# A change to a kernel

A Trainium2 kernel in raw Bass. Each change is traced through the code before it is run; then its result is given, and at the end why.

## The inputs

From the reference program:

~~~python
kernel_name = 'mk_adj_preln_d1_adj_r2_b2a7dd'
_drawn_inputs = setup_inputs
def setup_inputs(seed: int=0):
    np.random.seed(seed)
    _w = jnp.asarray
    def _rec_inputs():
        import jax
        import jax.numpy as jnp
        _gk = jax.random.key(seed)
        x = 7.22e-05 + 1 * jax.random.normal(jax.random.fold_in(_gk, 1), (4096, 512), jnp.float32)
        _a = jax.random.bernoulli(jax.random.fold_in(_gk, 2), 0.00195312, (4096, 4096))
        _a = jnp.logical_or(_a, jnp.swapaxes(_a, -1, -2))
        _a = jnp.logical_or(_a, jnp.eye(4096, dtype=bool))
        _af = _a.astype(jnp.float32)
        adj = _af
        return (x, adj)
    x, adj = _rec_inputs()
    def _L0_gnn_setup():
        import jax, jax.numpy as jnp
        import numpy as np
        N = 4096
        D = 512
        key = jax.random.key(seed)
        ks = jax.random.split(key, 13)
        w_scale = 1.0 / np.sqrt(D)
        inp = {'query': jax.random.normal(ks[0], (N, D), dtype=jnp.float32), 'key': jax.random.normal(ks[1], (N, D), dtype=jnp.float32), 'value': jax.random.normal(ks[2], (N, D), dtype=jnp.float32), 'adj_matrix': jax.random.randint(ks[3], (N, N), 0, 2).astype(jnp.float32), 'Wq': jax.random.normal(ks[4], (D, D), dtype=jnp.float32) * w_scale, 'bq': jax.random.normal(ks[5], (D,), dtype=jnp.float32) * 0.01, 'Wk': jax.random.normal(ks[6], (D, D), dtype=jnp.float32) * w_scale, 'bk': jax.random.normal(ks[7], (D,), dtype=jnp.float32) * 0.01, 'Wv': jax.random.normal(ks[8], (D, D), dtype=jnp.float32) * w_scale, 'bv': jax.random.normal(ks[9], (D,), dtype=jnp.float32) * 0.01, 'Wm': jax.random.normal(ks[10], (D, D), dtype=jnp.float32) * w_scale, 'bm': jax.random.normal(ks[11], (D,), dtype=jnp.float32) * 0.01}
        return inp
    _L0_gnn_all = _L0_gnn_setup()
    _L0_gnn_in = {k: v for k, v in _L0_gnn_all.items() if k in ('key', 'value', 'Wq', 'bq', 'Wk', 'bk', 'Wv', 'bv', 'Wm', 'bm')}
    del _L0_gnn_all
    return {'x': x, 'adj': adj, 'L0_gnn_key': _L0_gnn_in['key'], 'L0_gnn_value': _L0_gnn_in['value'], 'L0_gnn_Wq': _L0_gnn_in['Wq'], 'L0_gnn_bq': _L0_gnn_in['bq'], 'L0_gnn_Wk': _L0_gnn_in['Wk'], 'L0_gnn_bk': _L0_gnn_in['bk'], 'L0_gnn_Wv': _L0_gnn_in['Wv'], 'L0_gnn_bv': _L0_gnn_in['bv'], 'L0_gnn_Wm': _L0_gnn_in['Wm'], 'L0_gnn_bm': _L0_gnn_in['bm']}
def setup_inputs(seed=0):
    import zlib
    import numpy as np
    out = dict(_drawn_inputs(seed))
    spreads = {}
    factors = {'L0_gnn_bq': 64.0, 'L0_gnn_bk': 64.0, 'L0_gnn_bv': 6.089, 'L0_gnn_bm': 5.69}
    for name, (base, spread) in spreads.items():
        noise = np.random.default_rng([zlib.crc32(name.encode()), seed]).standard_normal(out[name].shape)
        drawn = base * np.exp(spread * noise) if base else spread * noise
        out[name] = jnp.asarray(drawn.astype(out[name].dtype))
    for name, factor in factors.items():
        out[name] = (out[name] * factor).astype(out[name].dtype)
    return out
~~~

## The kernel

This version passes the check below. Parts that the changes do not touch are left out, as marked.

~~~python
import concourse.bass as bass
from concourse import mybir
from contextlib import ExitStack
def adjacency_attention(nc, x, adj, key, value, Wq, bq, Wk, bk, Wv, bv, Wm, bm, out):
    fp32 = mybir.dt.float32
    fp16 = mybir.dt.float16
    bf16 = mybir.dt.bfloat16
    i32 = mybir.dt.int32
    ALU = mybir.AluOpType
    ACT = mybir.ActivationFunctionType
    X = mybir.AxisListType.X
    ABSMAX = bass.bass_isa.ReduceOp.absmax
# ... lines 13 to 16 left out
    CW = 512
    CM = CW // P
    NC = M // CW
    NB = N // P
    STEPS = NB * NC
    PASS = 2 * NC
    NPASS = STEPS // PASS
    LAG_P = 9
    LAG_V = 11
    NPAIR = NC // 2
# ... lines 27 to 31 left out
    PSCALE = 16384.0
# ... lines 33 to 35 left out
    with ctx:
        def sb(name, shape, dt=fp32):
# ... lines 38 to 50 left out
        qT = sb("qT", [P, 2, 2, ND, P], fp16)
        pT = sb("pT", [P, 2, 2, CM, P], fp16)
        ph = sb("ph", [P, 2, CW], fp16)
        row = sb("row", [P, 2, D], fp16)
        drop = sb("drop", [P, CW])
# ... lines 56 to 59 left out
        early = sb("early", [P, CW // 2])
# ... lines 61 to 78 left out
        OWN = 3
        unit = sb("unit", [P, OWN, NPAIR])
# ... lines 81 to 88 left out
        S = [bank("S0"), bank("S1")]
# ... lines 90 to 110 left out
        ROUND = {0: [W[0], O[0], O[1], S[0]], 1: [W[0], O[0], O[1], S[0]], 2: [W[0], O[0], O[1], S[1]]}
        B_BANKS = [M1, W[0], O[1], M0]
        def bank_of(n):
            if FILLS[n] == "B":
                return B_BANKS[n - FILLS.index("B")]
# ... lines 116 to 138 left out
        def k_pair(g, half, s, n=1):
            at = (g * 2 + half) * ND * CW + s * CW
            return Kbuf[:, :].bitcast(fp16)[:, at:at + n * CW]
# ... lines 142 to 151 left out
            at = (2 * j + half) * D
            return Vbuf[:, :].bitcast(fp16)[:, at:at + D]
        FIRST_ORDER, SECOND_ORDER = [0, 1, 5, 7, 4, 3, 6, 2], [4, 2, 5, 3, 6, 0, 7, 1]
        FIRST_PROBS, SECOND_PROBS = [2, 3, 4, 5, 6, 7, 0, 1], [6, 7, 2, 3, 0, 1, 4, 5]
# ... lines 156 to 167 stand in the diff
            return (FIRST_ORDER if j % PASS < NC else SECOND_ORDER)[j % NC]
        def probs_group_at(i, j):
            if isinstance(i, int) and i + j // PASS <= 0:
                return j % NC
            return (FIRST_PROBS if j % PASS < NC else SECOND_PROBS)[j % NC]
        def tile_of(i, j):
            return z_slot(j // NC % 2, group_at(i, j))
        def probs_of(i, u):
            return z_slot(u // NC % 2, probs_group_at(i, u))
        def ring(q, h, s):
            at = UNIT * 2 * ND * CW + (q * 4 + h * 2 + s) * CW
            return Kbuf[:, :].bitcast(fp16)[:, at:at + CW]
        def ring_slot(q):
            at = UNIT * 2 * ND * CW + q * 4 * CW
            return Kbuf[:, :].bitcast(fp16)[:, at:at + 4 * CW]
        def z_slot(p, g):
            return Zbuf[:, p, g * CW:(g + 1) * CW]
# ... lines 185 to 187 left out
        mixes = Zbuf[:, 0, 2 * CW:4 * CW]
        qS = ring_slot(MIX_Q).rearrange("p (h s n) -> p h s n", h=2, s=2 * ND)
        XF = M0
        LATE = [W[0], S[0], S[1]]
        CHAIN = {"T1": 3, "T2": 2, "T4": 2, "T3": 3}
        PIECES = [(w, t, s) for w in range(NU) for s in range(2) for t in CHAIN]
        HEAD = {1: (1, 2, 3, 4, 4, 5), 2: (8, 9, 10, 11, 11, 12), 3: (14, 15, 16, 17, 17, 18),
                4: (21, 22, 23, 24, 24, 25), 5: (29, 30, 31, 32, 32, 33), 6: (37, 38, 39, 40, None, 41)}
        def chain_before(m):
            return sum(CHAIN[t] for _, t, _ in PIECES[:m])
# ... lines 198 to 256 left out
        scores_done = sem("scores_done")
        z1_ready = sem("z1_ready")
        abs_ready = sem("abs_ready")
        drop_ready = sem("drop_ready")
# ... lines 261 to 264 left out
        pT_in = [sem(f"pT_in{s}") for s in range(2)]
        pT_spare = [sem(f"pT_spare{s}") for s in range(2)]
        last_row, last_T, last_hi, last_lo = sem("last_row"), sem("last_T"), sem("last_hi"), sem("last_lo")
        p_hi = sem("p_hi")
        p_lo = sem("p_lo")
        pv_done = sem("pv_done")
        split_seen, slot_seen = sem("split_seen"), sem("slot_seen")
# ... lines 272 to 275 left out
        kb_stored, kt_stored = sem("kb_stored"), sem("kt_stored")
        kept_in, kr_in = sem("kept_in"), {q: sem(f"kr_in{q}") for q in RING_Q}
        x_step, kt_hi, kt_lo = sem("x_step"), sem("kt_hi"), sem("kt_lo")
        s_steps, s_made, s_hi, s_ready = sem("s_steps"), sem("s_made"), sem("s_hi"), sem("s_ready")
        p1_mm, unit_mm, p1_ready, mixed, y_ready = sem("p1_mm"), sem("unit_mm"), sem("p1_ready"), sem("mixed"), sem("y_ready")
# ... lines 281 to 285 left out
        def wait(eng, s, v):
            if not (isinstance(v, int) and v <= 0):
                eng.wait_ge(s, v)
        class Step:
            def __init__(self, i, j):
                self.t, self.j, self.c, self.p = PASS * i + j, j, j % NC, (j // NC) % 2
                self.b = 2 * i + j // NC
                fixed = isinstance(i, int)
                t, b = (self.t, self.b) if fixed else (PASS + j, 2 + j // NC)
                late = fixed and i > 0
                self.has_scores = not late or t < STEPS
                self.has_max = t >= 1 and (not late or t - 1 < STEPS)
                self.has_P = t >= LAG_P and (not late or t - LAG_P < STEPS)
                self.has_V = t >= LAG_V and (not late or t - LAG_V < STEPS)
                self.i = i
                def row_at(stage, steady):
                    if fixed and self.t < 42:
                        found = [n + 1 for n in HEAD if HEAD[n][stage] == self.t]
# ... lines 304 to 313 stand in the diff
                self.halves_q = row_at(5, j in (0, NC + 1))
                self.has_next = not late or b + 1 < NB
                self.has_exp = b >= 1 and (not late or b - 1 < NB)
                self.has_out = b >= 2 and (not late or b - 2 < NB)
                self.more_adj = not late or t + ADJ_SLOTS < STEPS
                self.more_x = self.halves_q is not None and (not late or self.halves_q < NB)
                self.pair = NPAIR * 2 * i + (j - LAG_P) // 2
                self.p_turn = PASS // 2 * i + (j - LAG_P + 1) // 2
                self.p_before = PASS // 2 * i + (j - LAG_P) // 2
                self.v_turn = PASS // 2 * i + (j - LAG_V) // 2
                self.g = group_at(i, j)
                self.in_slot = NC * (j // NC) + (self.g if fixed and i == 1 else (FIRST_PROBS, SECOND_PROBS)[j // NC].index(self.g))
                self.strassen = self.has_scores and (not fixed or i >= TWO_FROM)
                self.three = self.strassen and NU > 2 and (not fixed or i >= THREE_FROM)
                order = list(range(NU if self.three else 2)) if self.strassen else []
                firsts = {g: (w, n) for w in order for n, g in enumerate(UNITS[w])}
# ... lines 330 to 335 stand in the diff
                if self.unit is not None:
                    self.count = self.before + order.index(self.w)
                    lates = [n for n in range(NC, j) if group_at(i, n) in seconds]
                    self.y_before = 3 * self.before + (order.index(self.w) if j < NC else len(order) + len(lates))
                self.prefetch = self.strassen and (not fixed or i < NPASS - 1)
                self.making = self.t - MAKE_STEP if fixed and MAKE_STEP - 1 <= self.t < MAKE_STEP + 2 * len(PIECES) else None
                self.adj_n = (PASS // ADJ_SLOTS) * i + j // ADJ_SLOTS
        def factor_at(s, what):
            if s.three:
                found = {**KEPT_TWO, **KEPT_THREE}.get((s.w, what))
                turns, passes, loads = TURNS_THREE, s.i - THREE_FROM, {q: (THREE_FROM - TWO_FROM) * len(TURNS_TWO[q]) for q in RING_Q}
            else:
                found = KEPT_TWO.get((s.w, what))
                turns, passes, loads = TURNS_TWO, s.nth, {q: 0 for q in RING_Q}
            if found is not None:
                return found, None
            q = next(q for q in RING_Q if (s.w, what) in turns[q])
            return q, 16 * (loads[q] + len(turns[q]) * passes + turns[q].index((s.w, what)) + 1)
# ... lines 354 to 360 left out
        def second(s):
            u = s.j - LAG_P
            return u % 2 == 1 and not (isinstance(s.t, int) and s.t - LAG_P < SECOND_ROW)
        def spare(u):
            return isinstance(u, int) and u >= STEPS - NC and u // 2 % 2 == 0
        def spares(u):
            return sum(spare(k) for k in range(u % 2, u, 2)) if isinstance(u, int) else 0
        def slot_of(u, turn):
            if spare(u):
                return adjb[:, turn, :].bitcast(fp16).rearrange("p (h m n) -> p h m n", h=2, m=CM)
            return pT[:, turn, :, :, :]
        def landed(eng, u, turn, before):
            if spare(u):
                wait(eng, pT_spare[turn], 16 * (spares(u) + before))
            else:
                wait(eng, pT_in[turn], 16 * (u // 2 - spares(u) + before))
        def own(t, b):
            return isinstance(t, int) and b < OWN
        def unit_of(t, b, p, k):
            return unit[:, b, k:k + 1] if own(t, b) else common[:, 3, k:k + 1]
# ... lines 381 to 385 left out
        def rows_p(s):
            if spare(s.t - LAG_P):
                return qT[:, (s.j - LAG_P) % 2, :, :, :].rearrange("p h s n -> p h (s n)")
            return osb[:, :].bitcast(fp16).rearrange("p (h n) -> p h n", h=2) if second(s) else ph[:, :, :]
        def run(engine, step):
            for i in range(FIRST):
                for j in range(PASS):
                    step(Step(i, j))
            with engine.Fori(FIRST, NPASS - 1) as i:
                for j in range(PASS):
                    step(Step(i, j))
            for j in range(PASS):
# ... lines 398 to 402 left out
        def _(sp):
            def load_adj(b, c, slot):
                sp.dma_start(adjb[:, slot, :], adj[bass.ds(b * P, P), c * CW:(c + 1) * CW])\
# ... lines 406 to 418 left out
            def load_factor(what, q):
                sp.dma_start(ring_slot(q), kt[FACTORS.index(what), :, :]).then_inc(kr_in[q] if q in kr_in else kept_in, 16)
            def h_T(s):
                wait(sp, h_split, s.turned - 1)
                sp.sem_inc(split_seen, 1)
                wait(sp, outp_done, s.turned - 4)
                sp.sem_inc(slot_seen, 1)
# ... lines 426 to 431 left out
            sp.dma_start(Wm_sb, Wm.rearrange("(k p) d -> p k d", p=P)).then_inc(m_in, 16)
            sp.dma_start(Wv_sb, Wv.rearrange("(p k) d -> p k d", k=ND)).then_inc(wv_in, 16)
            load_values([0, 1])
# ... lines 435 to 476 stand in the diff
                        dst = kt[FACTORS.index((w, t)), :, :].rearrange("p (h s n) -> p h s n", h=2, s=2)
                        sp.wait_ge(kt_lo, s.making + 1)
                        sp.dma_start(dst[:, :, part, half * 256:(half + 1) * 256], tb[:, :, :]).then_inc(kt_stored, 16)
                if s.c == 4 and s.has_out and not last_out(s):
                    wait(sp, o_split, s.b - 1)
                    sp.sem_inc(split_seen, 1)
                    if s.has_next:
                        wait(sp, qp_done, s.b + 2)
                        sp.sem_inc(slot_seen, 1)
                    sp.dma_start_transpose(ho[:, :, :, :].rearrange("p h s n -> p (h s) n"), rows).then_inc(o_in, 16)
                if s.halves_q is not None:
                    wait(sp, q_split, s.halves_q - 1)
                    sp.sem_inc(split_seen, 1)
                    wait(sp, scores_done, NC * (s.halves_q - 2))
                    sp.sem_inc(slot_seen, 1)
                    sp.dma_start_transpose(qT[:, 1 - s.p, :, :, :].rearrange("p h s n -> p (h s) n"), rows).then_inc(q_in, 16)
# ... lines 493 to 503 left out
                if s.making is not None:
                    if s.making in range(1, 2 * 3 * NU, 2):
                        w, k = divmod(s.making // 2, 3)
                        factor, g, at = (("B11", UNITS[w][0], 0), ("B21", UNITS[w][0], 2), ("B22", UNITS[w][1], 2))[k]
                        raw = Kbuf[:, :].bitcast(fp16)[:, g * 2 * ND * CW:(g + 1) * 2 * ND * CW]\
                            .rearrange("p (h n) -> p h n", h=2)[:, :, at * CW:(at + 2) * CW]
                        sp.dma_start(kt[FACTORS.index((w, factor)), :, :].rearrange("p (h n) -> p h n", h=2), raw).then_inc(kb_stored, 16)
                if isinstance(s.t, int) and s.t in (43, 44, 45, 48):
                    k = (43, 44, 45, 48).index(s.t)
                    if k == 0:
                        sp.wait_ge(kb_stored, 16 * 3 * NU)
                        sp.wait_ge(x_step, chain_before(8))
                        sp.wait_ge(scores_done, 43)
                    sp.wait_ge(kt_stored, 16 * (28 if k == 3 else 16))
                    load_factor(list(KEPT_TWO)[k], k)
                if isinstance(s.t, int) and s.t in (49, 50):
# ... lines 520 to 526 stand in the diff
                    sp.wait_ge(kb_stored, 16 * 3 * NU)
                    sp.wait_ge(scores_done, s.t)
                    what = list(KEPT_THREE)[s.j - 10]
                    load_factor(what, KEPT_THREE[what])
# ... lines 531 to 542 left out
        def _(pool):
# ... lines 544 to 548 left out
            def identity(nth):
                pool.memset(ident[:, :], 0.0).then_inc(ident_ready, 1)
                pool.wait_ge(ident_ready, 2 * nth - 1)
# ... lines 552 to 588 left out
            def first_row_units(k):
# ... lines 590 to 592 left out
                nc.gpsimd.tensor_scalar(unit[:, 0, k:k + 1], kst[:, 5, k:k + 1], qfirst[:, 2:3], None, ALU.mult)
# ... lines 594 to 627 left out
            def row_mixes(i):
                nth = i - TWO_FROM
                for p, full in enumerate(FULLS):
                    hi, lo = [qT[:, p, h, :, :].rearrange("p s n -> p (s n)") for h in range(2)]
                    wait(pool, q_in, 16 * (2 * i + p))
                    wait(pool, p_lo, PASS * (i - 1) + NC - 2)
# ... lines 634 to 636 left out
                wait(pool, p_lo, PASS * (i - 1) + NC)
                wait(pool, s_steps, 3 * nth + 2)
                nc.gpsimd.tensor_tensor(s1, a21, a22, ALU.add).then_inc(s_steps, 1)
                wait(pool, s_steps, 3 * nth + 3)
                nc.gpsimd.tensor_tensor(s2, s1, a11, ALU.subtract).then_inc(s_made, 1)
                wait(pool, s_made, 2 * nth + 1)
                nc.gpsimd.tensor_tensor(s4, a12, s2, ALU.subtract)
                nc.gpsimd.tensor_tensor(s3, a11, a21, ALU.subtract).then_inc(s_made, 1)
            def step(s):
# ... lines 646 to 682 left out
                if isinstance(s.t, int) and s.t == STEPS - PASS:
                    pool.wait_ge(kt_stored, 16 * 2 * len(PIECES))
# ... lines 685 to 692 left out
        def _(pe):
# ... lines 694 to 734 left out
            def bank_of_next():
                before = last_in_bank(fill)
                if before is not None:
                    by_act = read_by_act(before)
                    pe.wait_ge(start_act if by_act else start_dve, reads(before, by_act))
# ... lines 740 to 792 left out
            def unread(n):
                for _ in range(n):
                    nc.tensor.matmul(S[1][:, 0:P], ident[:, :], ident[:, :], start=True, stop=True)
# ... lines 796 to 814 left out
            sum_over_partitions(S[1][:, :], sum_q).then_inc(aside_mm, 1)
# ... lines 816 to 835 left out
            def landed_factor(s, what):
                q, loads = factor_at(s, what)
                if loads is not None:
                    wait(pe, kr_in[q], loads)
                return q
            def unit_product(ps, lhs, q, start):
                for f in range(2):
                    last = split_product(ps[:, :], [lhs[:, h, f, :] for h in range(2)], [ring(q, h, f) for h in range(2)],
                                         start and f == 0, f == 1, added=not start)
                return last
            def step(s):
                if s.has_scores:
# ... lines 848 to 853 left out
                    if s.unit is None:
                        wait(pe, z1_ready, s.t - 1)
                        for f in range(ND):
                            last = split_product(S[s.j % 2][:, :], [qT[:, s.p, h, f, :] for h in range(2)],
                                                 [k_pair(s.g, h, f) for h in range(2)], f == 0, f == ND - 1)
                        last.then_inc(scores_done, 1)
# ... lines 860 to 866 stand in the diff
                        unit_product(W[0], qS[:, :, 2:4, :], factor_at(s, "T2")[0], True).then_inc(unit_mm, 1)
                        unit_product(S[s.j % 2], qS[:, :, 0:2, :], landed_factor(s, "T1"), True).then_inc(unit_mm, 1)
                    elif s.unit == 2:
                        wait(pe, z1_ready, s.t - 1)
                        unit_product(LATE[s.w], qS[:, :, 4:6, :], landed_factor(s, "T3"), True).then_inc(scores_done, 1)
                    else:
                        wait(pe, z1_ready, s.t - 1)
                        unit_product(LATE[s.w], qT[:, 1, :, 2:4, :], landed_factor(s, "T4"), False).then_inc(scores_done, 1)
# ... lines 875 to 898 left out
                if s.has_V:
                    jw = s.j - LAG_V
                    if isinstance(s.t, int) and s.t - LAG_V >= STEPS - NC:
                        landed(pe, s.t - LAG_V, jw % 2, 1)
                    else:
                        wait(pe, pT_in[jw % 2], 16 * (s.v_turn + 1))
                    if jw % NC == 0:
                        wait(pe, o_split, s.b - 2)
                        if isinstance(s.t, int) and s.t < LAG_V + PASS:
# ... lines 908 to 913 left out
                    for m in range(CM):
                        if s.unit == 0 and m == CM - 1:
                            wait(pe, p1_ready, s.count + 1)
                            unit_product(S[s.j % 2], qT[:, 0, :, 2:4, :], landed_factor(s, "B21"), False).then_inc(scores_done, 1)
                        if s.unit == 1 and m == CM - 1:
                            wait(pe, mixed, 2 * s.count + 2)
                            wait(pe, s_ready, 2 * s.nth + 2)
                            unit_product(S[s.j % 2], qS[:, :, 6:8, :], landed_factor(s, "B22"), False).then_inc(scores_done, 1)
                        tile = probs_group_at(s.i, jw) * CM + m
                        last = split_product(O[(jw // NC) % 2][:, :], [slot_of(s.t - LAG_V, jw % 2)[:, h, m, :] for h in range(2)],
                                             [v_pair(tile, h) for h in range(2)],
                                             jw % NC == 0 and m == 0, jw % NC == NC - 1 and m == CM - 1)
                    last.then_inc(pv_done, 1)
                if s.projected is not None:
                    if isinstance(s.t, int) and s.t < NC:
                        pe.wait_ge(k_small, 4 * NPAIR)
                    elif isinstance(s.t, int) and s.t < PASS:
                        pe.wait_ge(start_dve, reads(FILLS.index("B"), False))
                    project_q(s.projected, s.projected - 4)
                if s.c == 3 and s.has_out and last_out(s):
                    pe.wait_ge(ident_ready, 4)
                    pe.wait_ge(kt_lo, 2 * len(PIECES))
# ... lines 936 to 960 left out
        def _(act):
            for n, b in enumerate((bq, bk, bv)):
                act.dma_start(bias_rows[n:n + 1, :], b.rearrange("(a d) -> a d", a=1)).then_inc(b_in, 16)
            def h_T(n, out_before):
                wait(act, xT_done, n)
                wait(act, outp_done, out_before)
                nc.scalar.activation(ho[:, 0, :, :].rearrange("p s n -> p (s n)"), M0[:, :], ACT.Copy).then_inc(h_hi, 1)
            def q_high(n, p):
                wait(act, qTp_done, n)
                nc.scalar.activation(qT[:, p, 0, :, :].rearrange("p s n -> p (s n)"), M0[:, :], ACT.Copy).then_inc(q_hi, 1)
            fill = 0
            def high_of(dst, scale):
                nonlocal fill
                act.wait_ge(start_mm, fill + 1)
                nc.scalar.activation(dst, bank_of(fill)[:, :], ACT.Copy, scale=scale).then_inc(start_hi, 1)
                fill += 1
            def high_of_pair(dst, scale):
                nonlocal fill
                nc.scalar.activation(dst, pair_of_banks(fill), ACT.Copy, scale=scale).then_inc(start_hi, 2)
# ... lines 980 to 989 left out
            def square_key(g, nth):
                act.wait_ge(k_in[g], 16)
                if nth > 0:
                    act.wait_ge(k_sum, nth)
# ... lines 994 to 996 left out
            def weights_transposed():
                nonlocal fill
                act.wait_ge(k_sum, NC)
                for k in range(0, ND, 2):
                    act.wait_ge(start_mm, fill + 2)
                    nc.scalar.activation(WmT[:, k:k + 2, :].rearrange("p k d -> p (k d)"), pair_of_banks(fill), ACT.Copy).then_inc(start_act, 2)
# ... lines 1003 to 1012 left out
            def high_b_of(k):
                nonlocal fill
                nc.scalar.activation(B_sb[:, 0, k, :], bank_of(fill)[:, :], ACT.Copy, scale=b_scale).then_inc(start_hi, 1)
# ... lines 1016 to 1024 left out
            nc.scalar.activation(qbias[:, :], S[1][:, :], ACT.Copy).then_inc(aside_read, 1)
            act.wait_ge(aside_mm, 2)
            nc.scalar.activation(qk, once, ACT.Copy).then_inc(aside_read, 1)
# ... lines 1028 to 1049 left out
            def value_high(j):
# ... lines 1051 to 1054 left out
                if by_pool(j):
                    act.wait_ge(v_scaled, sum(by_pool(k) for k in range(j + 1)))
                    nc.scalar.activation(v_pair(j, 0), v_stage(j), ACT.Copy).then_inc(v_hi, 1)
                else:
                    nc.scalar.activation(v_pair(j, 0), v_stage(j), ACT.Copy, scale=v_scale).then_inc(v_hi, 1)
            def step(s):
                if s.unit == 0:
                    wait(act, p1_mm, s.count + 1)
                    wait(act, p_lo, PASS * (s.i - 1) + NC + SECOND_PROBS.index(U_SLOTS[s.w]) + 1)
                    nc.scalar.activation(SUM_U[s.w], S[s.j % 2][:, :], ACT.Copy).then_inc(p1_ready, 1)
                if s.has_P:
                    u = s.j - LAG_P
                    if u % 2 == 0:
                        wait(act, exp_done, s.pair + 1)
                    if isinstance(s.t, int) and s.t - LAG_P < SECOND_ROW:
                        wait(act, pT_in[1 - u % 2], 16 * s.p_turn)
                    elif isinstance(s.t, int) and s.t - LAG_P >= STEPS - NC:
                        landed(act, s.t - LAG_P, u % 2, 0)
                    else:
                        wait(act, pT_in[u % 2], 16 * s.p_before)
                    if isinstance(s.t, int) and s.t - LAG_P == SECOND_ROW:
                        in_pairs(act, M // P - 1)
                    nc.scalar.activation(rows_p(s)[:, 0, :], probs_of(s.i, u), ACT.Copy, scale=PSCALE).then_inc(p_hi, 1)
                if s.making is not None and s.making >= 0:
                    half = s.making % 2
                    act.wait_ge(x_step, chain_before(s.making // 2 + 1))
                    wait(act, kt_stored, 16 * s.making)
                    nc.scalar.activation(tb[:, 0, :], XF[:, half * 256:(half + 1) * 256], ACT.Copy).then_inc(kt_hi, 1)
                if isinstance(s.t, int):
# ... lines 1084 to 1086 left out
                        key_high(s.t + FIRST_KEYS)
                    if s.t == B_OUT[0]:
                        high_b(True)
                    if s.t == B_OUT[1]:
# ... lines 1091 to 1096 stand in the diff
                    nc.scalar.activation(drop[:, :], tile_of(s.i, s.j), ACT.Abs).then_inc(abs_ready, 1)
                if s.c % 2 == 0 and s.has_exp:
                    k, pp = probs_group_at(s.i, s.j - NC) // 2, 1 - s.p
                    if s.c == 0:
                        wait(act, smax_ready, s.b)
# ... lines 1102 to 1114 stand in the diff
                    wait(act, xn_ready, s.halves_h)
                    wait(act, rstd_ready, s.halves_h)
                    wait(act, q_in, 16 * (s.halves_h - 2))
                    wait(act, o_in, 16 * (s.halves_h - 4))
                    nc.scalar.activation(row[:, 0, :], xq[:, :], ACT.Copy, scale=rstd[:, 2:3]).then_inc(h_hi, 1)
                if s.c == 3 and s.has_out and last_out(s):
                    act.wait_ge(outp_done, NB - 1)
                    for h in range(2):
                        act.wait_ge(last_T, h + 1)
                        nc.scalar.activation(ho[:, 0, 2 * h:2 * h + 2, :].rearrange("p s n -> p (s n)"), (M0, W[0])[h][:, 0:256],
                                             ACT.Copy).then_inc(last_hi, 1)
                if s.c == 3 and s.has_out and not last_out(s):
                    wait(act, rsum_ready, 3 * (s.b - 1))
                    wait(act, pv_done, NC * (s.b - 1))
                    wait(act, q_in, 16 * (s.b + 1) if s.has_next else 16 * (NB - 1))
                    nc.scalar.activation(row[:, 0, :], O[s.p][:, :], ACT.Copy, scale=rsum[:, 2:3]).then_inc(o_hi, 1)
                if s.halves_q is not None:
# ... lines 1132 to 1136 left out
                    nc.scalar.activation(row[:, 0, :], xq[:, :], ACT.Copy).then_inc(q_hi, 1)
# ... lines 1138 to 1147 left out
        def _(dve):
# ... lines 1149 to 1153 left out
            def normalise(n):
                wait(dve, stats_ready, n)
                nc.vector.tensor_scalar(xq[:, :], xq[:, :], mv[:, 0:1], 0.0, ALU.subtract, ALU.max).then_inc(xn_ready, 1)
# ... lines 1157 to 1188 left out
            def row_units(n, p, a, b, before):
# ... lines 1190 to 1195 left out
                nc.vector.tensor_scalar(unit[:, n - 1, a:b], kst[:, 5, a:b], qst[:, 2:3], None, ALU.mult)
                nc.vector.tensor_scalar(rs[:, p, 0, a:b], kst[:, 3, a:b], qst[:, 3:4], None, ALU.mult).then_inc(units_ready, 1)
                wait(dve, units_ready, before + 1)
# ... lines 1199 to 1202 left out
            def h_low(n):
                wait(dve, h_hi, n)
                nc.vector.scalar_tensor_tensor(out=ho[:, 1, :, :].rearrange("p s n -> p (s n)"), in0=M0[:, :], scalar=1.0,
                                               in1=ho[:, 0, :, :].rearrange("p s n -> p (s n)"),
                                               op0=ALU.mult, op1=ALU.subtract).then_inc(hT_ready, 1)
            def q_low(n, p):
                wait(dve, q_hi, n)
                nc.vector.tensor_tensor(qT[:, p, 1, :, :].rearrange("p s n -> p (s n)"), M0[:, :],
                                        qT[:, p, 0, :, :].rearrange("p s n -> p (s n)"), ALU.subtract).then_inc(q_ready, 1)
# ... lines 1212 to 1262 left out
            def low_of(high, low, scale):
                nonlocal fill
                dve.wait_ge(start_hi, sum(f != "Wm^T" for f in FILLS[:fill + 1]))
                nc.vector.scalar_tensor_tensor(out=low, in0=bank_of(fill)[:, :], scalar=scale, in1=high,
                                               op0=ALU.mult, op1=ALU.subtract).then_inc(start_dve, 1)
                fill += 1
            def low_of_pair(high, low, scale):
                nonlocal fill
                dve.wait_ge(start_hi, sum(f != "Wm^T" for f in FILLS[:fill + 2]))
                nc.vector.scalar_tensor_tensor(out=low, in0=pair_of_banks(fill), scalar=scale, in1=high,
                                               op0=ALU.mult, op1=ALU.subtract).then_inc(start_dve, 2)
# ... lines 1274 to 1284 left out
            nc.vector.tensor_copy(early[:, P:P + 3 * ND].rearrange("p (b k) -> p k b", b=3),
# ... lines 1286 to 1344 left out
            def value_low(j):
                if not by_pool(j):
                    dve.wait_ge(v_hi, j + 1)
                    nc.vector.scalar_tensor_tensor(out=v_pair(j, 1), in0=v_stage(j), scalar=v_scale,
                                                   in1=v_pair(j, 0), op0=ALU.mult, op1=ALU.subtract).then_inc(v_ready, 1)
            def make_factor(m):
                w, t, f = PIECES[m]
                b11, b12, b21, b22 = [[k_pair(g, h, f + at) for h in range(2)] for at in (0, 2) for g in UNITS[w]]
                terms = {"T1": [(b12[0], b11[0], ALU.subtract), (None, b12[1], ALU.add), (None, b11[1], ALU.subtract)],
                         "T2": [(b22[0], None, ALU.subtract), (None, b22[1], ALU.add)],
                         "T4": [(b21[0], None, ALU.subtract), (None, b21[1], ALU.add)],
                         "T3": [(b22[0], b12[0], ALU.subtract), (None, b22[1], ALU.add), (None, b12[1], ALU.subtract)]}
                wait(dve, kt_lo, 2 * m)
                for k, (first, second, op) in enumerate(terms[t]):
                    wait(dve, x_step, chain_before(m) + k)
                    nc.vector.tensor_tensor(XF[:, :], XF[:, :] if first is None else first,
                                            XF[:, :] if second is None else second, op).then_inc(x_step, 1)
            def low_of_mixes(s, k):
# ... lines 1363 to 1368 stand in the diff
                        wait(dve, drop_ready, s.t)
                    q, c = (s.j - 1) // NC % 2, group_at(s.i, s.j - 1)
                    last = tile_of(s.i, s.j - 1)
# ... lines 1372 to 1374 left out
                    if s.c == 0:
                        wait(dve, cmax_ready, s.t)
                        if own(s.t, s.b - 1):
# ... lines 1378 to 1381 left out
                            nc.vector.tensor_tensor(smx[:, q, 0:NPAIR], smx[:, q, 0:NPAIR], unit[:, s.b - 1, :], ALU.mult).then_inc(rowmax_ready, 1)
# ... lines 1383 to 1388 left out
                            nc.vector.tensor_tensor(smx[:, q, 0:NC], cmx[:, q, :], minus8[:, :], ALU.mult).then_inc(rowmax_ready, 1)
                            wait(dve, rowmax_ready, s.b + 2 * OWN)
                            nc.vector.tensor_reduce(smx[:, q, NC + 1:NC + 2], smx[:, q, 0:NC], X, ALU.min).then_inc(smax_ready, 1)
# ... lines 1392 to 1397 stand in the diff
                    nc.vector.tensor_tensor(SUM_U[s.w], W[0][:, :], SUM_U[s.w], ALU.add).then_inc(mixed, 1)
                    wait(dve, unit_mm, 2 * s.count + 2)
                    wait(dve, drop_ready, s.t)
# ... lines 1401 to 1407 stand in the diff
                    elif s.c == 0:
                        wait(dve, units_ready, s.b + 1 if not (isinstance(s.b, int) and s.b == 0) else 0)
                    if isinstance(s.t, int) and NC <= s.t < NC + ND:
# ... lines 1411 to 1414 left out
                    wait(dve, scores_done, s.t + 1)
                    wait(dve, adj_in[s.j % ADJ_SLOTS], 16 * (s.adj_n + 1))
                    wait(dve, p_lo, s.t - PASS - s.j + s.in_slot + 1)
                    wait(dve, drop_ready, s.t)
                    shift = rs[:, r, 3, s.g // 2:s.g // 2 + 1]
                    if not s.unit:
                        nc.vector.scalar_tensor_tensor(out=z, in0=S[s.j % 2][:, :], scalar=shift,
                                                       in1=adjb[:, s.j % ADJ_SLOTS, :], op0=ALU.add, op1=ALU.mult)\
                            .then_inc(z1_ready, 1)
                    else:
                        late = LATE[s.w]
                        bank, other = ((S[s.j % 2], SUM_U[s.w]), (late, SUM_W[s.w]), (late, SUM_U[s.w]))[s.unit - 1]
                        wait(dve, mixed, 2 * s.count + 2)
                        nc.vector.scalar_tensor_tensor(out=z, in0=bank[:, :], scalar=shift, in1=other,
# ... lines 1429 to 1435 stand in the diff
                        widest("K2", 1).then_inc(wide_done, 1)
                    if s.t == 1:
                        key_scales("K2")
                    if s.t == 3:
                        key_scales("K3")
                    if s.t == VB_LARGEST:
                        dve.wait_ge(v_sum, len(V_PARTS))
# ... lines 1443 to 1453 stand in the diff
                    nc.vector.tensor_tensor(tb[:, 1, :], XF[:, half * 256:(half + 1) * 256], tb[:, 0, :], ALU.subtract).then_inc(kt_lo, 1)
                if isinstance(s.t, int) and s.t < NC - FIRST_KEYS:
                    key_low(s.t + FIRST_KEYS)
# ... lines 1457 to 1469 left out
                    value_low(j)
                if s.has_scores:
                    wait(dve, abs_ready, s.t + 1)
                    if s.stats is not None:
# ... lines 1474 to 1481 stand in the diff
                if isinstance(s.t, int) and s.t == B_OUT[1]:
                    low_of_pair(*[B_sb[:, h, 2:4, :].rearrange("p k d -> p (k d)") for h in range(2)], b_scale)
                for j in v_tiles(s, 1):
# ... lines 1485 to 1499 left out
                if s.stats is not None:
                    mean_var()
                if s.halves_h is not None:
                    normalise(s.halves_h)
                if s.making is not None and s.making % 2 == 1 and s.making < 2 * len(PIECES) - 2:
                    make_factor((s.making + 1) // 2)
                if s.c == 3 and s.has_out:
# ... lines 1507 to 1510 left out
                    nc.vector.tensor_scalar(rsum[:, 1:2], rsum[:, 0:1], PSCALE, None, ALU.mult).then_inc(rsum_ready, 1)
                    wait(dve, rsum_ready, 3 * o + 2)
                    nc.vector.reciprocal(rsum[:, 2:3], rsum[:, 1:2]).then_inc(rsum_ready, 1)
                    if last_out(s):
                        dve.wait_ge(rsum_ready, 3 * NB)
                        dve.wait_ge(pv_done, STEPS)
# ... lines 1517 to 1519 left out
                        for h in range(2):
                            dve.wait_ge(last_hi, h + 1)
                            nc.vector.tensor_tensor(ho[:, 1, 2 * h:2 * h + 2, :].rearrange("p s n -> p (s n)"), (M0, W[0])[h][:, 0:256],
                                                    ho[:, 0, 2 * h:2 * h + 2, :].rearrange("p s n -> p (s n)"), ALU.subtract)\
                                .then_inc(last_lo, 1)
                    else:
                        wait(dve, o_hi, o + 1)
                        nc.vector.scalar_tensor_tensor(out=row[:, 1, :], in0=O[q][:, :], scalar=rsum[:, 2:3], in1=row[:, 0, :],
                                                       op0=ALU.mult, op1=ALU.subtract).then_inc(o_split, 1)
                if s.halves_h is not None:
                    wait(dve, h_hi, s.halves_h)
                    wait(dve, rstd_ready, s.halves_h)
                    nc.vector.scalar_tensor_tensor(out=row[:, 1, :], in0=xq[:, :], scalar=rstd[:, 2:3], in1=row[:, 0, :],
                                                   op0=ALU.mult, op1=ALU.subtract).then_inc(h_split, 1)
# ... lines 1534 to 1541 left out
                if s.halves_q is not None:
                    wait(dve, q_hi, s.halves_q)
                    nc.vector.tensor_tensor(row[:, 1, :], xq[:, :], row[:, 0, :], ALU.subtract).then_inc(q_split, 1)
# ... lines 1545 to 1573 left out
    for i, (shape, dtype) in enumerate(_OUTS):
# ... lines 1575 to 1579 left out
~~~

## The check

Each version is built for the chip and then run in the instruction-level simulator with its race detector on. The run must end, and the outputs must be finite and agree with the reference within bounds. A version can fail by a data race, a semaphore race, a deadlock, NaN or inf, wrong values, a read of memory that it has not written, or a refusal by the build. The simulator fills memory that was never written with NaN and refuses most reads of bytes that still belong to an earlier tile.

## Change 1, to the kernel above

~~~diff
--- before.py
+++ after.py
@@ -156,12 +156,12 @@
         UNIT, NU, MAKE_STEP, FIRST = 4, len(UNITS), 19, 4
         TWO_FROM, THREE_FROM = 3, 5
         RING_Q, MIX_Q = (4, 5, 6), 7
-        KEPT_TWO = {(0, "B11"): 0, (0, "T2"): 1, (1, "B11"): 2, (1, "T2"): 3}
-        KEPT_THREE = {(2, "B11"): -4, (2, "T2"): -3, (2, "B21"): -2, (1, "B22"): -1}
-        TURNS_TWO = {4: [(0, "B21"), (0, "B22"), (1, "B22"), (0, "T4"), (1, "T4")], 5: [(1, "B21"), (1, "T1"), (0, "T3")],
-                     6: [(0, "T1"), (1, "T3")]}
-        TURNS_THREE = {4: [(0, "B21"), (0, "B22"), (2, "B22"), (0, "T4"), (1, "T4")], 5: [(1, "B21"), (1, "T1"), (0, "T3"), (2, "T4")],
-                       6: [(0, "T1"), (2, "T1"), (2, "T3"), (1, "T3")]}
+        KEPT_TWO = {(0, "T2"): 0, (0, "T3"): 1, (0, "T4"): 2, (1, "T2"): 3}
+        KEPT_THREE = {(2, "T2"): -4, (2, "T3"): -3, (2, "T4"): -2, (1, "T3"): -1}
+        TURNS_TWO = {4: [(0, "B11"), (1, "B21"), (1, "T1"), (1, "T4")], 5: [(0, "B21"), (0, "T1"), (1, "B22")],
+                     6: [(1, "B11"), (0, "B22"), (1, "T3")]}
+        TURNS_THREE = {4: [(0, "B11"), (1, "B21"), (2, "B11"), (1, "B22"), (1, "T4")],
+                       5: [(0, "B21"), (0, "T1"), (2, "B21"), (2, "T1")], 6: [(1, "B11"), (0, "B22"), (1, "T1"), (2, "B22")]}
         def group_at(i, j):
             if isinstance(i, int) and i + j // PASS <= 0:
                 return j % NC
@@ -304,10 +304,10 @@
                         return found[0] if found else None
                     if not steady:
                         return None
-                    n = self.b + (3 if self.c >= 5 else 2)
+                    n = self.b + (3 if self.c >= 5 or stage == 0 else 2)
                     return n if not late or n <= NB else None
-                self.stats = row_at(0, self.c == 5)
-                self.halves_h = row_at(1, self.c == 6)
+                self.stats = row_at(0, j in (NC // 2, NC + 5))
+                self.halves_h = row_at(1, j in (NC // 2 + 1, NC + 6))
                 self.turned = row_at(2, self.c == 7)
                 self.projected = row_at(3, self.c == 7)
                 self.scaled = row_at(4, j in (0, NC + 4))
@@ -330,6 +330,7 @@
                 seconds = {g: (w, 3 - n) for w in order for n, g in enumerate(UNITS[w])}
                 self.w, self.unit = (firsts if j < NC else seconds).get(group_at(i, j), (0, None))
                 self.nth = i - TWO_FROM
+                self.early = self.strassen and 2 <= j < NC
                 self.before = 0
                 if self.strassen:
                     self.before = len(order) * (i - THREE_FROM) + 2 * (THREE_FROM - TWO_FROM)
@@ -435,42 +436,50 @@
             sp.wait_ge(dot_done, 1)
             sp.dma_start(xq[:, :], x[P:2 * P, :]).then_inc(x_in, 16)
             sp.dma_start(obias[:, :], bm.partition_broadcast(P)).then_inc(bm_in, 16)
-            FACTOR_STEPS = {3: ((0, "B22"), 4), 4: ((1, "T1"), 5), 5: ((2, "B22"), 4), 8: ((0, "T4"), 4), 9: ((2, "T4"), 5),
-                            10: ((1, "T3"), 6), 11: ((1, "T4"), 4), 12: ((1, "B21"), 5), 13: ((0, "T1"), 6), 15: ((0, "B21"), 4)}
+            AHEAD = {12: ((1, "T4"), 4), 13: ((0, "B21"), 5), 14: ((1, "B11"), 6), 15: ((0, "B11"), 4)}
+            STARTS_TWO = {3: ((0, "T1"), 5), 4: ((1, "T1"), 4), 5: ((1, "T3"), 6), **AHEAD}
+            STARTS_THREE = {3: ((0, "T1"), 5), 4: ((2, "B11"), 4), 5: ((1, "T1"), 6), 6: ((2, "T1"), 5), **AHEAD}
+            INNER_TWO = {2: ((1, "B21"), 4), 3: ((0, "B22"), 6), 4: ((1, "B22"), 5)}
+            INNER_THREE = {2: ((1, "B21"), 4), 3: ((0, "B22"), 6), 4: ((2, "B21"), 5), 5: ((1, "B22"), 4), 6: ((2, "B22"), 6)}
+            def load_probs(s):
+                u = s.j - LAG_P
+                wait(sp, p_lo, s.t - LAG_P + 1)
+                sp.sem_inc(split_seen, 1)
+                turn = s.t - LAG_P
+                if not isinstance(s.t, int) or turn < STEPS - NC:
+                    wait(sp, pv_done, s.t - LAG_P - 1)
+                elif turn >= STEPS - NC + 2:
+                    wait(sp, pv_done, turn - 3)
+                sp.sem_inc(slot_seen, 1)
+                sp.dma_start_transpose(slot_of(turn, u % 2).rearrange("p h m n -> p (h m) n"),
+                                       rows_p(s).rearrange("p h n -> p (h n)"))\
+                    .then_inc(pT_spare[u % 2] if spare(turn) else pT_in[u % 2], 16)
             def step(s):
                 rows = row[:, :, :].rearrange("p h d -> p (h d)")
                 if s.turned is not None and not (isinstance(s.t, int) and s.t < PASS):
                     h_T(s)
-                if s.strassen and s.j in FACTOR_STEPS:
-                    what, q = FACTOR_STEPS[s.j]
-                    what = (1, "B22") if what == (2, "B22") and not s.three else what
-                    if (s.three or what[0] < 2) and (s.prefetch or s.j < 12):
-                        sp.wait_ge(kt_stored, 16 * (2 * len(PIECES) if s.three else 32))
-                        wait(sp, scores_done, s.t)
-                        load_factor(what, q)
+                starts = STARTS_THREE if s.three else STARTS_TWO
+                if s.strassen and s.j in starts and (s.prefetch or s.j < 13):
+                    sp.wait_ge(kt_stored, 16 * (2 * len(PIECES) if s.three else 32))
+                    wait(sp, scores_done, s.t)
+                    load_factor(*starts[s.j])
+                if s.early:
+                    load_probs(s)
+                    inner = INNER_THREE if s.three else INNER_TWO
+                    if s.j in inner:
+                        if s.j == 4 or s.j == 6:
+                            wait(sp, unit_mm, 2 * s.before + s.j - 2)
+                        else:
+                            wait(sp, p1_mm, s.before + {2: 1, 3: 2, 5: 3}[s.j])
+                        load_factor(*inner[s.j])
                 if s.has_scores and s.more_adj:
                     wait(sp, z1_ready, s.t + 1)
                     sp.sem_inc(slot_seen, 1)
                     load_adj(s.b + (s.c + ADJ_SLOTS) // NC, group_at(s.i, s.j + ADJ_SLOTS), s.j % ADJ_SLOTS)
                 if s.turned is not None and isinstance(s.t, int) and s.t < PASS:
                     h_T(s)
-                if s.has_P:
-                    u = s.j - LAG_P
-                    wait(sp, p_lo, s.t - LAG_P + 1)
-                    sp.sem_inc(split_seen, 1)
-                    turn = s.t - LAG_P
-                    if not isinstance(s.t, int) or turn < STEPS - NC:
-                        wait(sp, pv_done, s.t - LAG_P - 1)
-                    elif turn >= STEPS - NC + 2:
-                        wait(sp, pv_done, turn - 3)
-                    sp.sem_inc(slot_seen, 1)
-                    sp.dma_start_transpose(slot_of(turn, u % 2).rearrange("p h m n -> p (h m) n"),
-                                           rows_p(s).rearrange("p h n -> p (h n)"))\
-                        .then_inc(pT_spare[u % 2] if spare(turn) else pT_in[u % 2], 16)
-                if s.three and s.j in (4, 7) or s.strassen and s.j == 6:
-                    w = (4, 6, 7).index(s.j)
-                    wait(sp, unit_mm, 2 * s.before + 2 * w + 2)
-                    load_factor(((2, "T1"), (0, "T3"), (2, "T3"))[w], (6, 5, 6)[w])
+                if s.has_P and not s.early:
+                    load_probs(s)
                 if s.making is not None:
                     if s.making >= 0:
                         (w, t, part), half = PIECES[s.making // 2], s.making % 2
@@ -520,7 +529,7 @@
                     if s.t == 49:
                         sp.wait_ge(x_step, chain_before(16))
                         sp.wait_ge(scores_done, 47)
-                    for what, q in ([((0, "B21"), 4), ((0, "T1"), 6)], [((1, "B21"), 5)])[s.t - 49]:
+                    for what, q in ([((0, "B11"), 4), ((0, "B21"), 5)], [((1, "B11"), 6)])[s.t - 49]:
                         load_factor(what, q)
                 if isinstance(s.t, int) and s.i == THREE_FROM - 1 and 10 <= s.j < 14:
                     sp.wait_ge(kt_stored, 16 * 2 * len(PIECES))
@@ -860,7 +869,7 @@
                     elif s.unit == 0:
                         wait(pe, z1_ready, s.t - 1)
                         pe.wait_ge(kept_in, 16 * (8 if s.three else 4))
-                        unit_product(S[s.j % 2], qT[:, 0, :, 0:2, :], factor_at(s, "B11")[0], True).then_inc(p1_mm, 1)
+                        unit_product(S[s.j % 2], qT[:, 0, :, 0:2, :], landed_factor(s, "B11"), True).then_inc(p1_mm, 1)
                     elif s.unit == 1:
                         wait(pe, z1_ready, s.t - 1)
                         wait(pe, s_ready, 2 * s.nth + 1)
@@ -1091,6 +1100,13 @@
                         high_b(False)
                 for j in v_tiles(s, 0):
                     value_high(j)
+                if s.strassen and s.j == 2:
+                    act.wait_ge(x_step, chain_before(16))
+                    wait(act, scores_done, PASS * s.i)
+                    for k in range(2):
+                        wait(act, s_made, 2 * s.nth + k + 1)
+                        nc.scalar.activation(qS[:, 0, 4 * k:4 * k + 4, :].rearrange("p s n -> p (s n)"), mixes[:, k * CW:(k + 1) * CW], ACT.Copy)\
+                            .then_inc(s_hi, 1)
                 if s.has_scores:
                     wait(act, z1_ready, s.t + 1)
                     wait(act, cmax_ready, s.t)
@@ -1102,13 +1118,6 @@
                     at = Zbuf[:, pp, 2 * k * CW:2 * (k + 1) * CW]
                     nc.scalar.activation(at, at, ACT.Exp, bias=smx[:, pp, NC + 1:NC + 2], scale=unit_of(s.t, s.b - 1, pp, k),
                                          accum_out=psums[:, pp, k:k + 1]).then_inc(exp_done, 1)
-                if s.strassen and s.j == 2:
-                    act.wait_ge(x_step, chain_before(16))
-                    wait(act, scores_done, PASS * s.i)
-                    for k in range(2):
-                        wait(act, s_made, 2 * s.nth + k + 1)
-                        nc.scalar.activation(qS[:, 0, 4 * k:4 * k + 4, :].rearrange("p s n -> p (s n)"), mixes[:, k * CW:(k + 1) * CW], ACT.Copy)\
-                            .then_inc(s_hi, 1)
                 for j in v_tiles(s, 1):
                     value_high(j)
                 if s.halves_h is not None:
@@ -1363,6 +1372,11 @@
                 wait(dve, s_hi, 2 * s.nth + k + 1)
                 high, low = [qS[:, h, 4 * k:4 * k + 4, :].rearrange("p s n -> p (s n)") for h in range(2)]
                 nc.vector.tensor_tensor(low, mixes[:, k * CW:(k + 1) * CW], high, ALU.subtract).then_inc(s_ready, 1)
+            def probs_low(s):
+                u = s.j - LAG_P
+                wait(dve, p_hi, s.t - LAG_P + 1)
+                nc.vector.scalar_tensor_tensor(out=rows_p(s)[:, 1, :], in0=probs_of(s.i, u), scalar=PSCALE,
+                                               in1=rows_p(s)[:, 0, :], op0=ALU.mult, op1=ALU.subtract).then_inc(p_lo, 1)
             def tile_max(s):
                 if s.has_max:
                     if not s.has_scores:
@@ -1392,6 +1406,9 @@
             def step(s):
                 r = s.p
                 z = tile_of(s.i, s.j)
+                if s.strassen and s.j == 3:
+                    for k in range(2):
+                        low_of_mixes(s, k)
                 if s.unit == 1:
                     wait(dve, p1_ready, s.count + 1)
                     wait(dve, unit_mm, 2 * s.count + 1)
@@ -1401,7 +1418,9 @@
                     wait(dve, p_lo, PASS * (s.i - 1) + NC + SECOND_PROBS.index(W_SLOTS[s.w]) + 1)
                     wait(dve, mixed, 2 * s.count + 1)
                     nc.vector.tensor_tensor(SUM_W[s.w], S[s.j % 2][:, :], SUM_U[s.w], ALU.add).then_inc(mixed, 1)
+                if s.early:
                     tile_max(s)
+                    probs_low(s)
                 if s.has_scores:
                     if isinstance(s.t, int) and s.t < NC:
                         dve.wait_ge(first_units, 2 * (s.c // 2 + 1))
@@ -1429,7 +1448,7 @@
                                                        op0=ALU.add, op1=ALU.add).then_inc(y_ready, 1)
                         wait(dve, y_ready, s.y_before + 1)
                         nc.vector.tensor_tensor(z, z, adjb[:, s.j % ADJ_SLOTS, :], ALU.mult).then_inc(z1_ready, 1)
-                if s.unit != 1:
+                if not s.early:
                     tile_max(s)
                 if isinstance(s.t, int):
                     if s.t == 0:
@@ -1443,11 +1462,8 @@
                         nc.vector.tensor_reduce(wmax[:, 4:5], vsum[:, :], X, ALU.max).then_inc(part_max, 1)
                 if s.stats is not None:
                     row_stats(s.stats)
-                if s.has_P:
-                    u = s.j - LAG_P
-                    wait(dve, p_hi, s.t - LAG_P + 1)
-                    nc.vector.scalar_tensor_tensor(out=rows_p(s)[:, 1, :], in0=probs_of(s.i, u), scalar=PSCALE,
-                                                   in1=rows_p(s)[:, 0, :], op0=ALU.mult, op1=ALU.subtract).then_inc(p_lo, 1)
+                if s.has_P and not s.early:
+                    probs_low(s)
                 if s.making is not None and s.making >= 0:
                     dve.wait_ge(kt_hi, s.making + 1)
                     half = s.making % 2
@@ -1474,8 +1490,6 @@
                         wait(dve, bn_ready, s.stats)
                     nc.vector.tensor_scalar(drop[:, :], drop[:, :], *limits_of(s), ALU.is_lt, ALU.mult)\
                         .then_inc(drop_ready, 1)
-                if s.strassen and s.j in (2, 3):
-                    low_of_mixes(s, s.j - 2)
                 if isinstance(s.t, int) and s.t == B_OUT[0]:
                     for k in range(2):
                         low_of(B_sb[:, 0, k, :], B_sb[:, 1, k, :], b_scale)
~~~

### Trace

1. The hunks in order.
 - KEPT and TURNS tables: which factor sits in kept slots 0..3 and -4..-1, and which go through ring slots 4, 5, 6 (`kr_in`).
 - `stats` and `halves_h` move to j = NC//2 and NC+5, and NC//2+1 and NC+6.
 - New flag `early`: strassen and 2 <= j < NC.
 - SP: the start tables, `load_probs`, inner loads keyed on `p1_mm` and `unit_mm`, and the order of probs against adj.
 - SP at t 49, 50: the initial ring loads.
 - PE: `factor_at` becomes `landed_factor` for B11.
 - ACT: the high halves of the mixes move before the abs and exp.
 - DVE: `low_of_mixes` for both k moves to the top of step j=3; `tile_max` and `probs_low` come before the z write when early, and otherwise `tile_max` follows z.

2. Constants. PASS = 2*NC. M = 4096 and CW = 512 give NC = 8 and PASS = 16; N = 4096 gives NB = 32, STEPS = 256, NPASS = 16. FIRST_ORDER is [0,1,5,7,4,3,6,2] and SECOND_ORDER is [4,2,5,3,6,0,7,1]. UNITS is not printed. SP's old loads in the first half fit three units where `s.three` holds and two elsewhere. KEPT_TWO is loaded at t 43..48.

3. Ring sequence, three units, per pass. TURNS_THREE[4] is B11(0), B21(1), B11(2), B22(1), T4(1). The SP loads into slot 4 are: prefetched at j=15 B11(0); j=2 inner B21(1); j=4 start B11(2); j=5 inner B22(1); j=12 T4(1). The order matches, five loads. Slot 5 has TURNS B21(0), T1(0), B21(2), T1(2), and loads 13: B21(0), 3: T1(0), 4 inner: B21(2), 6 start: T1(2). Four match. Slot 6 has B11(1), B22(0), T1(1), B22(2), and loads 14: B11(1), 3 inner: B22(0), 5 start: T1(1), 6 inner: B22(2). Four match.

4. Two units. Slot 4 TURNS: B11(0), B21(1), T1(1), T4(1); loads 15, inner 2, start 4 T1(1), 12 T4(1). Match. Slot 5: B21(0), T1(0), B22(1); loads 13, 3, inner 4. Match. Slot 6: B11(1), B22(0), T1... the table has B11(1), B22(0), T3(1); loads 14, inner 3, start 5 T3(1). Match. The prefetch in pass 4 for pass 5 loads B11(0), B21(0), B11(1), the first turns of TURNS_THREE. In the three-unit branch `loads` is 2*len(TURNS_TWO[q]), 8, 6, 6. Pass 3 starts with the t 49, 50 loads, one each. The counts agree.

5. Every factor must be found. Three units need B11, B21, B22, T1..T4 for w = 0, 1, 2. Kept: T2(0), T3(0), T4(0), T2(1), T2(2), T3(2), T4(2), T3(1). Ring: B11(0,1,2), B21(0,1,2), B22(0,1,2), T1(0,1,2), T4(1). That is 8+13 = 21, complete. Two units: kept T2(0), T3(0), T4(0), T2(1); ring B11, B21, B22, T1 for both, T4(1), T3(1): 14. Complete. In PE's `T2` call, `factor_at(...)[0]` is used without a wait; T2 is always kept and `kept_in` covers it.

6. Does a load overwrite a slot before its read? Reading order in the first half, three units: firsts are ordered over j 0..7 by UNITS. Each unit has unit 0 at one j and unit 1 at another. The `wait(p1_mm, before + {2:1,3:2,5:3})` implies unit 0 at j 0/2, and so on; U_SLOTS are not shown. By old code, `unit_mm` waits at j=4 (w=0, 2*before+2), 6 (w=1, +4), 7 (w=2, +6). The new j=4 wait is 2*before+2 and the j=6 wait is 2*before+4, consistent with unit 1 of w=0 around j=3 or 4. With six unit tiles in eight steps, j=2..7 are the likely unit tiles: w0 at 2,3, w1 at 4,5, w2 at 6,7.

7. Question: does the SP wait at j=2 for p1_mm count 1 cover the read of slot 4 by B11(0)? B11(0) is read at P1 of unit 0, which increments `p1_mm`; then B21(1) loads. Slot 6 at j=3 waits p1_mm 2, i.e. w=1's P1 has read B11(1). If P1 of w=1 runs at step j=4 or earlier in PE order, SP in its step 3 waits on something later, which is a deadlock only if PE cannot reach it without SP's later work. The values 1, 2, 3 at j = 2, 3, 5 fit firsts at j=2,3,5 or so with pairs such as (5,4) (7,3) (6,2): FIRST_ORDER positions 5→2, 7→3, 4→4, 3→5, 6→6, 2→7. So unit 0 at j=2, 3, 6 and unit 1 at j=4, 5, 7 if UNITS are (5,4), (7,3), (6,2). SECOND_ORDER [4,2,5,3,6,0,7,1] and FIRST_PROBS do not contradict it.

8. Under that reading the old waits, `unit_mm` at j=4 (+2), j=6 (+4), j=7 (+6), land exactly at unit-1 steps 4, 5 and 7. But the new p1_mm count 3 at j=5 would be P1 of w=2 at step 6. Slot 4 then holds B11(2), read by that P1, before B22(1) loads, and B22(1) is wanted in PE step 5 if unit 1 of w=1 is at j=5. Is that a circular wait? B22(1) is read by PE in step 5 at `s.unit == 1 and m == CM - 1`, which precedes step 6's P1 in PE order. SP waits for P1 of w=2 before loading B22(1), and PE waits for B22(1) before it. This would deadlock, so the order decides.

9. UNITS by the other evidence. Two-unit mode old load at j=6: w index 1, T3(0) into slot 5 after unit_mm 2*before+4, slot 5 having held T1(1), so unit 1 of w=1 is at j<=6. The old j=4 load of T1(2) into slot 6, after T1(0) was read, has w=0's unit 1 at j<=4. With unit 0 needing three tiles before, orders (2,3),(4,5),(6,7) give unit-1 steps 3, 5, 7 and loads a step later at 4, 6, and at 7 for the last. Pairs (5,7), (4,3), (6,2) would also satisfy these. The seconds in SECOND_ORDER, j = 8+{4:0, 2:1, 5:2, 3:3, 6:4, 0:5, 7:6, 1:7}: with (5,7) unit 3 (first group) and unit 2 (second) fall at 10 and 14; (4,3) at 8, 11; (6,2) at 12, 9.

10. The seconds map assigns group n=0 unit 3 (T4) and n=1 unit 2 (T3). T4 adds onto LATE with start False, so unit 2 must precede unit 3 for each w. With (5,7): unit 2 is at 14, unit 3 at 10, wrong. With (4,3): 11 after 8, wrong. So first element must come later in SECOND_ORDER and earlier in FIRST_ORDER. Candidates: (5,4): unit 2 at 8, unit 3 at 10, good. (7,3): 11, 14, good. (6,2): 9, 12, good. This fixes UNITS as (5,4), (7,3), (6,2), up to the order of w, of which (5 at j=2), (7 at 3), (6 at 6) is natural; {5,7,6} are the only possible firsts, since (5,2) with (6,4) fails as 4 comes before 6 in FIRST_ORDER, while (7,4) and (5,3) remain conceivable.

11. So P1 happens at j=2, 3, 6 and unit 1 at j=4, 5, 7 for every such pairing. The numbering by w: `order.index(w)` counts P1, so w order follows 5, 7, 6. Slot 4 in three mode: B22(1) is needed at PE step j=5 and SP loads it only after `p1_mm` reaches before+3, P1 of the third unit at j=6.12. Step 11 conflicts with the start loads. The start at j=6 puts T1(2) over B21(2) after only `scores_done` of step 5, so B21(2) is read by step 5 and the firsts sit at j = 2, 3, 5. Step 10 wrongly excluded group 3: if there is a third pair, UNITS (5,4), (7,6), (3,2) give unit 1 at j = 4, 6, 7 and unit 2 before unit 3 at 8/10, 12/14, 9/11. That satisfies the order constraints of steps 9 to 11, and the cycle of steps 8 and 11 disappears.

13. Ring reuse on that map. `load_probs` at step t waits `pv_done` t-10, which PE's own step t supplies, so inner loads follow PE's step j. B21(1) lands for step 3, B22(0) for 4, B21(2) for 5, B22(1) for 6, B22(2) for 7. Each start overwrites a factor whose step `scores_done` covers; each inner one is covered by `p1_mm` or `unit_mm`. Each `kr_in` load follows the PE read of the previous one, so no two share a semaphore in flight.

14. Startup. At t=43..45 the T factors of w=0 need 16 stores, and T2(1) needs 28: both match PIECES. B11(1) is issued at t=50, after PE's step 50, and is read at 51.

15. Mixes: ACT at j=2 waits `s_made`, which needs `p_lo` from j=0 and q rows from j=0; Pool's placement is left out. DVE reads `mixes` at j=3, before z of groups 3 and 2 (j=5, 7) overwrites them.

16. Rows: stats at j=4 gives b+3, halves at 5 the same row; `o_in` covers `row`, transposed out at c=4. After HEAD's row 7, t=45 gives row 8 and t=52 row 9, with no gap.

17. The riskiest access, with three units, is B22(1) over B11(2) in slot 4; `wait(sp, p1_mm, s.before + ...)` with 3 at j=5 closes it. No fault remains on the printed lines, so a pass is the forecast.

Verdict before the run: it passes the check (chance of passing: 80 in 100).

### Result

The version failed with a data race.

~~~text
RaceCondition: Single-core race (core 0)
READ(drop) without proper synchronization with prior op WRITE(drop) which is DVE instruction #570, but this READ is only synchronized with DVE instructions through #567.
Prior Instruction I-7525 : DVE TensorScalarPtr wait:S[abs_ready]>=50 out=[dt.float32@drop_set:[[512, 128], [1, 512]]] in=[dt.float32@drop_set:[[512, 128], [1, 512]], dt.float32@common_set+4:[[16, 128], [1, 1]], dt.float32@common_set+8:[[16, 128], [1, 1]]] op0=AluOpType.is_lt reverse0=False op1=AluOpType.mult reverse1=False apply_transpose=False is_tensor_scalar_addr=False is_scalar_tensor_tensor=False is_tensor_tensor_scan=False negate_second_output=False  update:S[drop_ready]++1
Current Instruction I-7526 : DVE TENSOR_TENSOR_REDUCE_ADD_MAX out=[dt.float32@Zbuf_set+512:[[8192, 128], [1, 512]], dt.float32@cmx_set+1:[[16, 128], [1, 1]]] in=[dt.float32@drop_set:[[512, 128], [1, 512]], dt.float32@Zbuf_set+512:[[8192, 128], [1, 512]], -340000000000000000000000000000000000000, 1] isa_opcode=174 verify=True op_name=TENSOR_TENSOR_REDUCE_ADD_MAX rd1_en=True subdim=0 shape=CustomDveShape.TTSS imm2=0.0 row=2 perf_max=0 stateful=False 
~~~

## Trying a fix

The message sets the write of `drop` by I-7525 (DVE #570, which waits `abs_ready>=50` and raises `drop_ready`) against its read by the next DVE instruction, ordered only through #567. The wait for 50 is `s.t + 1` at t = 49. The reader takes `Zbuf_set+512`, group 1, which FIRST_ORDER places at j = 1, so it is `tile_max` of t = 50, j = 2. `tile_max` waits for `drop_ready` only `if not s.has_scores`; otherwise it relied on the wait before the z write or, in unit 1, on the one after `unit_mm`. The change calls it for every `s.early` step ahead of z, and unit 0 has no such wait. A repair must supply `drop_ready >= s.t`, or an explicit drain, before the read. Inside `tile_max` one condition covers all early steps. `probs_low` has its own `p_hi` wait.

~~~diff
--- before.py
+++ after.py
@@ -1380,5 +1380,5 @@
             def tile_max(s):
                 if s.has_max:
-                    if not s.has_scores:
+                    if not s.has_scores or s.early:
                         wait(dve, drop_ready, s.t)
                     q, c = (s.j - 1) // NC % 2, group_at(s.i, s.j - 1)
~~~

At t = 50 the reader waits for `drop_ready` 50, which is exactly the increment of I-7525. That instruction precedes it on the same engine and needs only z and Abs of t = 49, so no cycle arises. No count or buffer changes. The remaining risk is a second fault hidden behind this one in the reordered mixes, the earlier row statistics or the ring loads, some of which rest on left-out lines; the printed orders seem consistent. Chance of passing: 77 in 100.

The patched version passed the check.

The pass confirms that the missing `drop_ready` wait was the whole failure under the check; the patched version was not run on a chip. The patch cures the fault and keeps the reorder. In unit 1 the wait repeats one already passed. An early step whose `s.unit` is None lacked the wait just as unit 0 did, and the one condition covers it too. `probs_low`, queued behind `tile_max`, now also waits for the drop write. Waiting in the `if s.early:` block before `tile_max(s)` would also serve. The doubts about left-out lines did not show in this run.

## Why change 1 failed

Queue order does not protect a VectorE read of what the instruction before it wrote. The Trainium skill's VectorE page says so: neither the queue nor the DRAIN makes a same-engine read-after-write safe. That page measured stale scalars and tile tails; a full-width read like this one is not among those cases, so the harm on a chip is unclear. Before the change, the score block's semaphore wait stood ahead of the read.

The trace in hindsight. No step traced the move of `tile_max` ahead of the z write. Step 1 lists "`tile_max` and `probs_low` come before the z write when early", and steps 2 to 16 never return to it. Listing the waits ahead of the new place at j = 2 would have shown the gap. No step asked which wait protects `drop`, so "No fault remains on the printed lines" in step 17 is false.

Step 17 ranked the ring load of B22(1) as riskiest, and that load was not what failed; the patched version leaves it unchanged and passes. The pairings in steps 6, 7 and 10 and the deadlock in step 8 and the opening of step 11 fell with the UNITS worked out later in step 11, which absorbed the missing step 12. Those UNITS are inferred, since the table is not printed. Step 8 is also false where it says that the old waits "land exactly at unit-1 steps 4, 5 and 7": they stand at j = 4, 6 and 7. The recounts hold: 21 and 14 factors, the ring turns, and rows 8 and 9 at t = 45 and 52.

To carry over. When a VectorE block moves ahead of another on the same queue, list the semaphore waits it used to inherit from the code before it, and check that every earlier write or read it depends on, by VectorE or by another engine, is still covered by a wait at or before its new place.
